# A change to a kernel

A Trainium2 kernel in raw Bass. Each change is traced through the code before it is run; then its result is given, and at the end why.

## The inputs

From the reference program:

~~~python
kernel_name = 'mk_adaln_d1_jaxref_r4_6a21e9'
~~~

The reference program's inputs, by name, type and shape:

~~~text
L0_attn_x: float32 [8, 512, 256]
L0_attn_wq: float32 [256, 256]
L0_attn_bq: float32 [256]
L0_attn_wk: float32 [256, 256]
L0_attn_bk: float32 [256]
L0_attn_wv: float32 [256, 256]
L0_attn_bv: float32 [256]
L0_attn_wo: float32 [256, 256]
L0_attn_bo: float32 [256]
L0_ffn_shared_up: float32 [2, 128, 256]
L0_ffn_shared_down: float32 [2, 256, 128]
L0_ffn_routed_up: float32 [16, 128, 256]
L0_ffn_routed_down: float32 [16, 256, 128]
L0_ffn_router_w: float32 [16, 256]
L0_c: float32 [8, 256]
L0_wmod: float32 [256, 1536]
~~~

## The kernel

This version passes the check below. Parts that the changes do not touch are left out, as marked.

~~~python
import concourse.bass as bass
from concourse import mybir
from contextlib import ExitStack
F32 = mybir.dt.float32
F16 = mybir.dt.float16
U32 = mybir.dt.uint32
I32 = mybir.dt.int32
ALU = mybir.AluOpType
ACT = mybir.ActivationFunctionType
AX = mybir.AxisListType
B, S, D = 8, 512, 256
H, DH = 16, 16
E, NSH, NEX = 128, 2, 18
NR, TOPK = NEX - NSH, 4
P = 128
TT = S // P
DC = D // P
G, GH = 4, 4
U = GH * TT
NGELU = 3
VW = DH + 1
NW, WL = 8, 2 * DC * NEX * E // 8
NST = 3
VROW = 2 * -(-(H * VW + P // 4 - VW) // 2)
EPS = 1e-5
SCALE = DH ** -0.5
MINGATE = 0.25
SETS = [0, 5, 10, 14, 18]
SETLEN = 5
NG = B * G
V_KINDS = ("max", "maxT", "oT", "wo", "v", "logit", "gateT")
R_KINDS = ("warm", "first", "exp", "onT", "h1T", "qk", "h2T", "up")
AUG = (16 * 14, 16 * 12)
SKIPPED = {"qk": 2}
F_KINDS = ("first", "onT", "h1T", "qk", "h2T")
NV, NRB = 3, 3
WARM = 2
PER = {"max": 64, "maxT": 4, "exp": 64, "oT": 4, "onT": 2, "wo": 2, "v": 2, "logit": 1, "gateT": 1,
       "h1T": 2, "first": 8, "qk": 4, "h2T": 2, "up": NEX, "pv": 16, "down": NEX * TT}
FIRST, LIGHT = -1, 6
BESIDE = {("stats1", 0): (-5, 14.04), ("rows1", 0): (-5, 18.48), ("x_pre", 0): (-6, 22.95), ("h1T", 0): (-4, 2.15),
# ... lines 42 to 53 left out
MOVED = {("qk", 2, 1): (1, 7.0), ("gates_in", 3, 7): (36, 21.86), ("qk", 0, 7): (24, 14.63), ("oT", 0, 0): (4, 3.87),
# ... lines 55 to 91 left out
HEAD = [("x_pre", 0, 1), ("h1T", 0, 0), ("h1T", 1, 0), ("late", 0, 0), ("first", 0, 0), ("first", 1, 0), ("first", 2, 0), ("first", 3, 0)]
EARLY = {("first", 4): 3.35, ("first", 5): 5.32, ("first", 6): 9.51, ("first", 7): 11.99, ("qk", 2): 11.62, ("qk_out",
    2): 9.19, ("qk", 3): 14.45, ("qk_out", 3): 14.0, ("qk_in", 2): 17.67, ("qk_in", 3): 19.56, ("v", 0): 15.41, ("v",
    1): 23.64, ("wsplit", 0): 22.7, ("wsplit", 1): 29.22, ("wsplit", 2): 30.16, ("mods", 0): 1.78, ("stage", 3):
    17.74, ("stage", 4): 22.4, ("stage", 5): 22.71}
SPLITS = [(0, 3), (0, 7), (0, 11), (2, 11), (3, 9)]
LEAD = {"light": (12, 0, 6), "full": (2, 0, 0), "first": (8, 6, 12)}
MOST = {"max": [0.32, 0.65, 3.42, 5.98, 7.42, 8.23, 12.51, 13.14], "exp": [0.72, 3.47, 5.81, 7.1, 9.55, 13.0, 13.8,
    15.73], "down": [0, 2.79, 6.26, 9.87, 13.06], "up": [16.68, 17.34, 18.49, 19.57, 29.9], "gated": [16.17, 19.89,
    22.01, 22.6, 27.23], "hi": [17.39, 23.59, 24.93, 29.04, 29.84], "turn": [17.05], "early": [22.64, 26.67, 26.83,
    26.96, 28.36, 28.39, 28.39, 28.97], "pv": [22.48, 28.87, 28.87, 29.9], "ahead": [24.49, 25.43, 25.66, 27.37,
    28.33, 29.9, 29.9, 29.9], "oraw": [29.9]}
SECOND = {"max": [2.09, 3.9, 5.22, 7.37, 9.06, 11.24, 12.82, 13.56], "exp": [0, 3.46, 5.22, 7.23, 9.34, 11.29, 12.87,
    15.24], "down": [0, 4.08, 7.43, 10.95, 12.97], "up": [17.03, 17.86, 22.64, 24.69, 29.9], "gated": [17.37, 20.17,
    22.87, 23.65, 29.48], "hi": [19.69, 25.89, 27.99, 28.18, 29.8], "turn": [17.17], "early": [15.04, 18.8, 19.32,
    21.0, 25.24, 25.39, 28.32, 29.9], "pv": [13.31, 27.3, 29.13, 29.9], "ahead": [21.78, 23.7, 24.08, 24.62, 27.06,
    28.14, 29.34, 29.88], "oraw": [29.9]}
THIRD = {"max": [0.97, 2.42, 4.65, 7, 9, 10.72, 13, 17.03], "exp": [0, 3.1, 4.63, 7.28, 8.64, 10.33, 12.8, 13.48],
    "down": [0.73, 4.44, 7.42, 10.89, 14.47], "up": [17.05, 17.72, 17.91, 18.77, 20.58], "gated": [10.96, 11.03,
    19.14, 21.46, 26.35], "hi": [19.53, 23.7, 24.47, 24.82, 25.34], "turn": [18.11], "early": [18.55, 19.47, 22.25,
    23.73, 23.9, 27.16, 27.58, 29.27], "pv": [24.75, 27.39, 28.71, 29.9], "ahead": [23.07, 24.49, 28.79, 28.8, 29.05,
    29.9, 29.9, 29.9], "oraw": [29.9]}
LAST = {"max": [0, 0, 2.82, 5.76, 8.69, 10.15, 11.68, 14.81], "exp": [0, 4.02, 6.19, 7.18, 8.81, 11.54, 13.3, 14.45],
    "down": [0.07, 4.79, 7.45, 10.55, 13.42], "up": [17.94, 18.66, 20.01, 23.5, 23.86], "gated": [18.57, 22.62, 23.01,
    23.83, 29.9], "hi": [19.39, 20.09, 23.75, 25.88, 28.32], "turn": [18.62], "early": [3.14, 3.43, 3.43, 3.43, 3.43,
    3.43, 3.73, 6.35], "pv": [27.17, 28.58, 28.64, 29.3], "ahead": [24.5, 25.6, 25.83, 28.38, 28.65, 29.39, 29.66,
    29.9], "oraw": [29.9]}
LIGHTLY = {"max": [0.21, 4.43, 6.94, 8.16, 9.89, 10.98, 12.98, 16.09], "exp": [2.43, 6.87, 6.93, 10.71, 11.03, 15.35,
    15.53, 18.13], "down": [5.92, 16.23, 20.07, 22.1, 27.3], "up": [0, 0, 4.8, 5.4, 11.34], "gated": [6.43, 7.44,
    17.78, 20.93, 24.17], "hi": [22.3, 24.1, 24.62, 29.61, 29.69], "turn": [24.35], "early": [21.07, 26.22, 29.43,
    29.54, 29.9, 29.9, 29.9, 29.9], "pv": [15.6, 21.1, 24.41, 29.08], "ahead": [15.1, 22.68, 24.4, 24.43, 25.03,
    26.88, 27.08, 28.67], "oraw": [29.36]}
AFTER = {"max": [0, 0, 0, 0, 6.46, 6.95, 10.67, 18.38], "exp": [0, 0.39, 0.39, 0.39, 0.56, 0.77, 2.35, 3.85], "down":
    [1.44, 8.44, 11.69, 17.88, 20.57], "up": [1.16, 2.97, 6.83, 15.66, 19.46], "gated": [6.13, 11.36, 13.81, 19.34,
    25.51], "hi": [11.91, 14.18, 21.59, 24.96, 26.4], "turn": [25.08], "early": [16.37, 27.54, 28.58, 29.19, 29.19,
    29.32, 29.9, 29.9], "pv": [4.79, 4.85, 11.03, 22.23], "ahead": [10.9, 14.69, 17.13, 17.38, 20.84, 20.84, 21.45,
    25.77], "oraw": [10.47]}
OPENING = {"max": [0.19, 0.36, 3.65, 5.27, 5.85, 7.22, 9.78, 10.31], "exp": [4.14, 11.77, 16.24, 18.67, 18.83, 22.19,
    26.42, 28.11], "down": [2.29, 6.8, 10.99, 14.94, 20.03], "up": [24.53, 25.56, 27.44, 27.44, 27.78], "gated": [0,
    0, 0, 2.85, 12.72], "hi": [17.36, 22.83, 25.12, 28.25, 29.9], "turn": [26.7], "early": [14.92, 17.49, 18.59,
    22.96, 24.39, 26.61, 27.21, 29.9], "pv": [29.9, 29.9, 29.9, 29.9], "ahead": [26.9, 27.34, 28.16, 28.57, 29.48,
    29.9, 29.9, 29.9], "oraw": [15.64]}
TURN_BY_SCALAR = (0, 1)
PLACES = [MOST, SECOND, THIRD, LAST, LIGHTLY, AFTER, OPENING]
def by_scalar(item):
    kind, n, b = item
    return kind in ("maxT", "oraw") and b == 0 or kind == "maxT" and n in TURN_BY_SCALAR
def downs_before_final(n, b):
    return NEX * TT if n else NEX * TT - (2 if b < B - 1 else 2 * (NEX - SETS[3]))
def act_slot(b, c):
    return (NEX * b + c) % SETLEN
def group(kind, g):
    return [(kind, g % G * U + u, g // G) for u in range(U)] if 0 <= g < NG else []
def pairs(items):
    return [items[k:k + 2] for k in range(0, len(items), 2)]
def lead(g):
    return LEAD["first" if g == FIRST else "light" if g + 1 < LIGHT else "full"]
def slot(g, put):
    at = PLACES[6 if g == FIRST else 4 if g < LIGHT else 5 if g >= NG else g % G]
    before = lead(g - 1) if g > FIRST else (0, 0, 0)
    done, _, begun = before
    maxima, exps = pairs(group("max", g + 1)[done:]), pairs(group("exp", g)[begun:])
    ahead, early = pairs(group("max", g + 2)[:lead(g)[0]]), pairs(group("exp", g + 1)[:lead(g)[2]])
    turn = [("maxT", (g + 1) % G, (g + 1) // G)] if 0 <= g + 1 < NG else []
    ups = [(c, b) for b in range(B) for k in range(4) if 4 * b + 6 + k == g for c in range(SETS[k], SETS[k + 1])]
    downs = [(c, b) for b in range(B) for k in range(4) if 4 * b + 7 + k == g for c in range(SETS[k], SETS[k + 1])]
    if g < LIGHT:
        cut = len(ahead) - lead(g)[1] // 2
        for k, items in enumerate(maxima + [turn] * len(turn) + ahead[:cut]):
            put(at["max"][8 * k // (len(maxima) + len(turn) + cut)] + .01 * k, *items)
        ahead = ahead[cut:]
    else:
        for k, items in enumerate(maxima):
            put(at["max"][8 - len(maxima) + k], *items)
        put(at["turn"][0], *turn)
    for k, items in enumerate(exps):
        put(at["exp"][8 * k // len(exps)] + .01 * k, *items)
    for k, (c, b) in enumerate(downs):
        for t in range(TT):
            apart = 50 * (t // 2) if b == B - 1 and c >= SETS[3] else 0
            put(at["down"][k] + .8 * t + apart, ("down", TT * c + t, b))
    for k, (c, b) in enumerate(ups):
        put(at["up"][k], ("up", c, b))
        put(at["gated"][k], ("gated", c, b))
        put(at["hi"][k], ("act_hi", c, b))
    for k, items in enumerate(early):
        put(at["early"][k], *items)
    for k, items in enumerate(ahead):
        put(at["ahead"][k], *items)
    if 0 <= g < NG:
        for kc in range(TT):
            put(at["pv"][kc], ("pv", g % G * TT + kc, g // G))
        put(at["oraw"][0], ("oraw", g % G, g // G))
def plan():
    spots = []
    def put(g, place, *items):
        spots.extend((30 * g + place, len(spots) + k, item) for k, item in enumerate(items))
    for (kind, n), (at, usual) in BESIDE.items():
        for b in range(B):
            g, place = MOVED.get((kind, n, b), (at + 4 * b, usual))
            if b > 0 or kind not in ("x_pre", "stats1", "rows1", "h1T", "qk", "qk_out", "qk_in", "no_max", "v"):
                if (kind, n, b) not in HEAD:
                    put(g, place, (kind, n, b))
    for (kind, n), place in EARLY.items():
        put(FIRST, place, (kind, n, 0))
    for n, (g, place) in enumerate(SPLITS):
        put(g, place, ("wsplit", n + 3, 0))
    put(0, 0, ("stage", 6, 0), ("stage", 7, 0))
    for g in range(FIRST, NG + 7):
        slot(g, lambda place, *items: put(g, place, *items))
    return HEAD + [item for _, _, item in sorted(spots)]
PLAN = plan()
def ring(kinds, banks, lent=0):
    found, order, held, user = {}, list(range(banks)), [], {banks: ("setup", banks, 0)}
    for item in PLAN:
        values = kinds is V_KINDS and item[0] == "pv" and item[1] % TT == 0
        if lent and item == ("v", 1, 0):
            order.insert(0, banks)
        if lent and item == ("up", 0, 0):
            order.remove(banks)
        if item[0] in kinds or values:
            n = [n for n in order if n not in held][0]
            found[item] = n, user.get(n)
            user[n] = item
            order.remove(n)
            order.append(n)
            held += [n] * values
        if item[0] == "oraw" and kinds is V_KINDS:
            n = held.pop()
            order.remove(n)
            order.append(n)
    return found, user.get(banks)
def rings():
    banks, lent = {}, []
    for kinds, number in ((V_KINDS, NV), (R_KINDS, NRB)):
        found, last = ring(kinds, number, 1)
        banks.update(found)
        lent.append(last)
    return banks, lent, ring(F_KINDS, 2)[0]
RINGS, LAST_LENT, F_RING = rings()
def wait(eng, sem, per, b, k):
    value = b * per + k
    if isinstance(value, int) and value <= 0:
        return
    eng.wait_ge(sem, value)
def block_kernel(nc, x, c_t, wmod, wqkvo, bqk_in, bv, bo, w_up, w_down, router, out):
    q_d = nc.dram_tensor("q_parts", (2, DC, P, S), F16, kind="Internal").ap()
    k_d = nc.dram_tensor("k_parts", (2, DC, P, S), F16, kind="Internal").ap()
    gmod_d = nc.dram_tensor("gate_mods", (B, 2 * D), F32, kind="Internal").ap()
    gate_d = nc.dram_tensor("gates_by_expert", (NR, S), F32, kind="Internal").ap()
    ctx = ExitStack()
    with ctx:
        def sb(name, shape, dt=F32):
            return ctx.enter_context(nc.sbuf_tensor(name, shape, dt))
        def sem(name):
            return ctx.enter_context(nc.semaphore(name))
# ... lines 248 to 252 left out
        wr = [sb(f"router_{n}", [P, DC, NR], F16) for n in ("hi", "lo")]
        wu = [sb(f"up_{n}", [P, DC, NEX * E], F16) for n in ("hi", "lo")]
        wd = [sb(f"down_{n}", [P, NEX, D], F16) for n in ("hi", "lo")]
        bqk = sb("bqk", [P, 4])
        bv_all = sb("bv_all", [P, D])
# ... lines 258 to 273 left out
        o_raw = sb("o_raw", [P, G, S])
        act = [sb(f"act_{n}", [P, SETLEN, S], F16) for n in ("hi", "lo")]
        gelu = sb("gelu", [P, NGELU, S])
        gates = sb("gates", [P, 8, S])
# ... lines 278 to 294 left out
        ident_wide = probs[:, 10, :]
        wide = [gelu[:, 0:2, :].rearrange("p a n -> p (a n)").bitcast(F16).rearrange("p (k n) -> p k n", k=4), act[1][:, 0:4, :]]
        pick = probs[:, 14, 0:12].rearrange("p (k w) -> p k w", w=2)
        shift = probs[:, 15, 0:16].rearrange("p (n k w) -> p n k w", n=2, w=2)
# ... lines 299 to 303 left out
        VB = [ctx.enter_context(nc.psum_tensor(f"vector_bank{n}", [P, S], F32)) for n in range(NV)]
        RB = [ctx.enter_context(nc.psum_tensor(f"scalar_bank{n}", [P, S], F32)) for n in range(NRB)]
        DB = [ctx.enter_context(nc.psum_tensor(f"down_bank{n}", [P, S], F32)) for n in range(2)]
        def heads_of(row):
            return row[:, 0:H * VW].rearrange("p (h w) -> p h w", h=H)[:, :, 1:VW]
        def four_times(row):
            return row.rearrange("p (h r d) -> p h r d", r=4, d=DH)
        def first_heads(weights):
            return weights[:, 0:P].rearrange("p (h d) -> p h d", d=DH).unsqueeze(2).broadcast_to([P, 8, 4, DH])
        def piece(parts, n):
            part = parts[n // (NW // 2)]
            flat = part[:].rearrange("p a n -> p (a n)")
            n = n % (NW // 2)
            return flat[:, WL * n:WL * (n + 1)]
        made = {k: sem(f"made_{k}") for k in PER}
        taken = {k: sem(f"taken_{k}") for k in PER}
        s_const = sem("constants_ready")
        s_w4, s_mod_in = [sem("wqk_loaded"), sem("wvo_loaded")], [sem("mod0_loaded"), sem("mod1_loaded")]
# ... lines 322 to 340 left out
        s_ehi, s_gated, s_elo = sem("expert_hi_made"), sem("expert_gated"), sem("expert_lo_made")
        s_fin, s_sum, s_out = sem("experts_times_gb"), sem("experts_added"), sem("out_stored")
        s_wide, s_rep = [sem("first_weights_hi"), sem("first_weights_lo")], sem("identity_spread")
        s_pick, s_pickT = sem("row_choices"), sem("biases_by_row")
        s_aug0, s_aug1 = sem("first_score_operand_constants"), sem("other_operand_constants")
        block = ctx.enter_context(nc.Block())
        def bank(item):
            return (RB + DB[1:] if item[0] in R_KINDS else VB + DB[:1])[RINGS[item][0]]
        def wait_taken(eng, user):
            if user:
                kind, n, b = user
                if kind == "setup":
                    eng.wait_ge(s_setup_v, 5)
                elif kind == "pv":
                    wait(eng, taken["pv"], G, b, n // TT + 1)
                elif kind != "warm":
                    wait(eng, taken[kind], PER[kind], b, n + 1 - SKIPPED.get(kind, 0))
        def wait_bank(eng, item):
            wait_taken(eng, RINGS[item][1])
        def wait_f(eng, item):
            if F_RING[item][1]:
                kind, n, b = F_RING[item][1]
                wait(eng, made_lo[kind], PER[kind], b, n + 1 - SKIPPED.get(kind, 0))
        @block.sync
        def _(sp):
            def stage(n):
                if n >= NST:
                    sp.wait_ge(s_wlo, n - NST + 1)
                src = w_up[P * (n // 2):P * (n // 2 + 1), WL * (n % 2):WL * (n % 2 + 1)] if n < NW // 2 else \
                    w_down[:, WL * (n - NW // 2):WL * (n - NW // 2 + 1)]
                sp.dma_start(w_st[:, n % NST, :], src).then_inc(s_wst[n % NST], 16)
# ... lines 372 to 385 left out
            for kind, n, b in PLAN:
# ... lines 387 to 400 left out
                elif kind == "qk_in":
                    m, t = divmod(n, 2)
                    if n == (2 if b == 0 else 0) and b < 2:
                        sp.wait_ge(s_aug0, 2)
                        sp.wait_ge(s_aug1, 2 + 2 * TT)
                    wait(sp, s_qkst[t], 64, b, 32 * m)
                    wait(sp, made["exp"], 64, b - 1, 0)
                    wait(sp, made["max"], 64, b - 1, 0)
                    for odd in range(2):
                        for row, part in ((0, 0), (16, t == 0), (48, t)):
                            src = (q_d, k_d)[t][int(part), m].rearrange("(p two d) t -> two d p t", two=2, d=DH)[odd]
                            at = 64 * odd + row
                            sp.dma_start((qa, ka)[t][at:at + DH, 4 * m:4 * m + 4, :], src).then_inc(s_aug[m], 16)
                elif kind == "no_max":
                    if b < 2:
                        sp.wait_ge(s_aug0, 2)
                        sp.wait_ge(s_aug1, 2 + 2 * TT)
                    wait(sp, made["exp"], 64, b - 1, 0)
                    for odd in range(2):
                        at = 64 * odd + 32
                        sp.dma_start(qa[at:at + 1, :, :], qa[at + 1:at + 2, :, :]).then_inc(s_aug[0], 16)
                elif kind == "gates_out":
                    wait(sp, taken["gateT"], 1, b, 1)
# ... lines 424 to 439 left out
                elif kind == "gb":
                    wait(sp, s_fin, 2, b, 0)
                    sp.dma_start(gb_all[:, 0, :], gmod_d[b, D:2 * D].partition_broadcast(P)).then_inc(s_gb, 16)
                elif kind == "ga":
# ... lines 444 to 454 left out
        def _(pool):
# ... lines 456 to 466 left out
            def power(b, m, r, s_stats, s_rs):
                wait(pool, s_stats, 12, b, 8)
                pool.tensor_scalar(r[:], m[:, :, 1], EPS, None, ALU.add).then_inc(s_rs, 1)
                wait(pool, s_rs, 2, b, 1)
                pool.tensor_tensor(r[:], r[:], minus_half[:], ALU.pow).then_inc(s_rs, 1)
# ... lines 472 to 474 left out
            def lo_part(kind, n, b, hi, lo, s_lo):
                wait(pool, taken[kind], PER[kind], b, n + 1 - SKIPPED.get(kind, 0))
                pool.tensor_tensor(lo, f_ring[:, F_RING[kind, n, b][0], :], hi, ALU.subtract).then_inc(s_lo, 1)
            for item in PLAN:
# ... lines 479 to 497 left out
                elif kind == "first":
                    pair, w = divmod(n, 2)
                    wait(pool, taken[kind], PER[kind], b, n + 1)
                    pool.tensor_tensor((q_aug, k_aug)[w][0][:, pair, :], f_ring[:, F_RING[item][0], :], act[0][:, n % SETLEN, :],
                                       ALU.add).then_inc(s_first, 1)
# ... lines 503 to 513 left out
                elif kind == "final" and b < B - 1:
                    wait(pool, s_fin, 2, b, n + 1)
                    xs = x_post[:, 2 * n:2 * n + 2, :]
                    pool.tensor_tensor(xs, xs, rows[:, 2 * n:2 * n + 2, :], ALU.add).then_inc(s_sum, 1)
                elif kind == "act_hi":
                    wait(pool, s_ehi, NEX, b, n + 1)
                    if n < NSH:
                        wait(pool, taken["up"], NEX, b, n + 1)
                    c = act_slot(b, n)
                    pool.tensor_tensor(act[1][:, c, :], gelu[:, n % NGELU, :], act[0][:, c, :],
                                       ALU.subtract).then_inc(s_elo, 1)
        @block.scalar
        def _(scalar):
# ... lines 527 to 535 left out
            def split_out(item, src, hi, func, **how):
                f = f_ring[:, F_RING[item][0], :]
                scalar.activation(hi, src, func, **how)
                wait_f(scalar, item)
                scalar.activation(f, src, func, **how).then_inc(taken[item[0]], 1)
            for item in PLAN:
# ... lines 542 to 546 left out
                elif kind == "wsplit":
                    scalar.wait_ge(s_wst[n % NST], 16 * (n // NST + 1))
                    scalar.activation(piece((wu[0], wd[0]), n), w_st[:, n % NST, :], ACT.Copy).then_inc(s_whi, 1)
                elif kind == "act_hi" and n >= NSH:
                    wait(scalar, made["down"], NEX * TT, b, (n + 1 - SETLEN) * TT)
                    wait(scalar, s_gated, NR, b, n - NSH + 1)
                    scalar.activation(act[0][:, act_slot(b, n), :], gelu[:, n % NGELU, :], ACT.Copy).then_inc(s_ehi, 1)
                if kind == "oraw" and by_scalar(item):
                    wait(scalar, made["oT"], 4, b, 0)
                    wait(scalar, made["pv"], G * TT, b, TT * (n + 1))
                    scalar.activation(o_raw[:, n, :], bank(("pv", n * TT, b))[:], ACT.Copy).then_inc(taken["pv"], 1)
                elif kind == "maxT" and by_scalar(item):
                    wait(scalar, made["maxT"], 4, b, n + 1)
                    for j in range(GH):
                        at = 32 + 64 * (j % 2)
                        ins = scalar.activation(q_aug[b % 2][at:at + 1, 2 * n + j // 2, :],
                                                bank(item)[:].bitcast(F16)[32 * j:32 * j + 1, 0:S], ACT.Copy)
                    ins.then_inc(taken["maxT"], 1)
                if kind not in R_KINDS or kind == "warm":
                    continue
                src = bank(item)
                wait(scalar, made[kind], PER[kind], b, n + 1 - SKIPPED.get(kind, 0))
                if kind == "exp":
                    g, kc = n // U, n % U // GH
# ... lines 571 to 573 left out
                    if n % GH == 0:
                        wait(scalar, made["pv"], G * TT, b, (g - 1) * TT + kc + 1)
                    scalar.activation(probs[:, n % U, :], src[:], ACT.Exp, scale=SCALE).then_inc(taken[kind], 1)
                elif kind == "h1T":
                    if n == 0:
                        if b == 0:
                            scalar.wait_ge(s_mod0, 2)
                        wait(scalar, made["v"], 2, b, 0)
                    split_out(item, src[:], h1[0][:, n, :], ACT.Identity, bias=mods[:, b, n:n + 1], scale=mods[:, b, 2 + n:3 + n])
                elif kind == "first":
# ... lines 584 to 595 left out
                elif kind == "onT":
                    wait(scalar, made["up"], NEX, b - 1, 0)
                    wait(scalar, made["logit"], 1, b - 1, 0)
                    split_out(item, src[:], z[0][:, n, :], ACT.Copy)
                elif kind == "h2T":
                    if n == 0:
                        if b == 0:
                            scalar.wait_ge(s_setup_v, 2)
                        wait(scalar, made["wo"], 2, b, 2)
                    split_out(item, src[:], z[0][:, n, :], ACT.Identity, bias=mods[:, b, 4 + n:5 + n], scale=mods[:, b, 6 + n:7 + n])
                elif kind == "up":
                    wait(scalar, s_elo, NEX, b, n - NGELU + 1)
                    if n < NSH:
                        wait(scalar, made["down"], NEX * TT, b, (n + 1 - SETLEN) * TT)
                        scalar.activation(act[0][:, act_slot(b, n), :], src[:], ACT.Gelu).then_inc(s_ehi, 1)
                    scalar.activation(gelu[:, n % NGELU, :], src[:], ACT.Gelu).then_inc(taken[kind], 1)
        @block.vector
        def _(dve):
            def ln_stats(src, st, m, s_ln, b, ready, per, k):
                wait(dve, ready, per, b, k)
                for t in range(TT):
                    dve.bn_stats(st[:, t, 0:6], src[:, t, :]).then_inc(s_ln, 1)
                for t in range(TT):
                    wait(dve, s_ln, 12, b, t + 1)
                    dve.bn_aggr(m[:, t, :], st[:, t, 0:6]).then_inc(s_ln, 1)
            def ln_rows(dst, src, m, r, s_ln, s_rs, b):
                wait(dve, s_rs, 2, b, 2)
                for t in range(TT):
                    dve.tensor_scalar(dst[:, t, :], src[:, t, :], m[:, t, 0:1], r[:, t:t + 1],
                                      ALU.subtract, ALU.mult).then_inc(s_ln, 1)
# ... lines 626 to 639 left out
            dve.wait_ge(s_silu, 1)
            dve.tensor_scalar(silu_t, silu_t, 1.0, None, ALU.add).then_inc(s_silu, 1)
            dve.wait_ge(s_silu, 2)
            dve.reciprocal(silu_t, silu_t).then_inc(s_silu, 1)
# ... lines 644 to 649 left out
            for n, add in ((0, 0.0), (2, 1.0)):
                dve.tensor_scalar(mods[:, :, n:n + 2], made_mods[:, :, n:n + 2], add, None, ALU.add).then_inc(s_mod0, 1)
            for m in range(2):
                lo4, hi4 = (w4[k][:, 2 * m:2 * m + 2].rearrange("p w c n -> p (w c n)") for k in (1, 0))
# ... lines 654 to 667 left out
            for item in PLAN:
# ... lines 669 to 671 left out
                if kind == "late":
                    dve.wait_ge(s_setup_mm, 2)
                    for n, add in ((4, 0.0), (6, 1.0)):
                        dve.tensor_scalar(mods[:, :, n:n + 2], made_mods[:, :, n:n + 2], add, None, ALU.add).then_inc(s_setup_v, 1)
                    g = DB[1][0:B, 0:2 * D]
                    dve.wait_ge(s_setup_mm, 3)
# ... lines 678 to 692 left out
                elif kind == "rows1" and b > 0:
                    wait(dve, made["h1T"], 2, b, 0)
                    ln_rows(rows1, x_pre, mv[0], rstd[0], s_ln1, s_rs1, b)
                elif kind == "stats2":
# ... lines 697 to 729 left out
                elif kind == "final":
                    if n == 0:
                        wait(dve, s_gb, 16, b, 16)
                        wait(dve, made["h2T"], 2, min(b + 1, B - 1), 2)
                    wait(dve, made["down"], NEX * TT, b, downs_before_final(n, b))
                    part = rows[:, 2 * n:2 * n + 2, :]
                    dve.tensor_tensor(part, DB[n][:].rearrange("p (t d) -> p t d", t=2),
                                      gb_all[:, 0:1, :].broadcast_to([P, 2, D]), ALU.mult).then_inc(s_fin, 1)
                    if b == B - 1:
                        wait(dve, s_fin, 2, b, n + 1)
                        xs = x_post[:, 2 * n:2 * n + 2, :]
                        dve.tensor_tensor(xs, xs, part, ALU.add).then_inc(s_sum, 1)
                elif kind == "gated" and n >= NSH:
                    g = gelu[:, n % NGELU, :]
                    quarter, rest = divmod(n - NSH, 4)
                    if rest == 0:
                        wait(dve, s_gld[quarter % 2], 32, b, 16 * (quarter // 2 + 1))
                    wait(dve, taken["up"], NEX, b, n + 1)
                    dve.tensor_tensor(g, g, gates[:, (n - NSH) % 8, :], ALU.mult).then_inc(s_gated, 1)
                elif kind == "oraw" and not by_scalar(item):
                    wait(dve, made["oT"], 4, b, 0)
                    wait(dve, made["pv"], G * TT, b, TT * (n + 1))
                    dve.tensor_copy(o_raw[:, n, :], bank(("pv", n * TT, b))[:]).then_inc(taken["pv"], 1)
                if kind not in V_KINDS or by_scalar(item):
                    continue
                src = bank(item)
                done = taken[kind]
                wait(dve, made[kind], PER[kind], b, n + 1)
                if kind == "max":
                    u = n % U
                    at = 32 * (u // 8 * 2 + u % 2)
                    dve.tensor_reduce(neg_max[:, (u // 2) % TT, at:at + 1],
                                      src[:], AX.X, ALU.max, negate=True).then_inc(done, 1)
                elif kind == "maxT":
                    for j in range(GH):
                        at = 32 + 64 * (j % 2)
                        ins = dve.tensor_copy(q_aug[b % 2][at:at + 1, 2 * n + j // 2, :], src[:].bitcast(F16)[32 * j:32 * j + 1, 0:S])
                    ins.then_inc(done, 1)
                elif kind == "oT":
                    o = src[:].rearrange("p (h w) -> p h w", h=H)
                    if n == 0:
                        wait(dve, made["h2T"], 2, b, 0)
                        wait(dve, s_sum, 2, b - 1, 0)
                    dve.reciprocal(rsum[:, n % 2, :], o[:, :, 0]).then_inc(s_on, 1)
# ... lines 774 to 781 left out
                elif kind == "v":
                    if n == 0:
                        dve.wait_ge(s_aug1, 2 + 2 * TT)
                        wait(dve, made["pv"], G * TT, b - 1, 0)
                    by_head = bv_all[:].rearrange("p (h w) -> p h w", h=H)
                    for t in range(2):
                        ins = dve.tensor_tensor(heads_of(v_aug[b % 2][:, 2 * n + t, :]),
                                                src[:, t * D:(t + 1) * D].rearrange("p (h w) -> p h w", h=H),
                                                by_head, ALU.add)
                    ins.then_inc(done, 1)
                elif kind == "logit":
                    dve.tensor_copy(logits[:].rearrange("p t e -> p (t e)"), src[:, 0:TT * NR]).then_inc(done, 1)
# ... lines 794 to 797 left out
        def _(pe):
            def split_product(dst, pairs):
                terms = [(a, b) for st, mo in pairs for a, b in ((st[0], mo[0]), (st[0], mo[1]), (st[1], mo[0]))]
                for n, (a, b) in enumerate(terms):
                    ins = pe.matmul(dst, a, b, start=n == 0, stop=n == len(terms) - 1)
                return ins
            def modulations(part):
                pe.wait_ge(s_mod_in[min(part, 1)], 16)
                if part < 2:
                    for k, col in list(enumerate((0, D, 3 * D, 4 * D)))[2 * part:2 * part + 2]:
                        for half in range(2):
                            for c in range(DC):
                                o = DB[0][:, (2 * k + half) * B:(2 * k + half + 1) * B]
                                ins = pe.matmul(o, wmod_st[:, c, col + P * half:col + P * half + P], silu[:, c, :],
                                                start=c == 0, stop=c == DC - 1)
                else:
                    for k, col in enumerate((2 * D, 5 * D)):
                        for c in range(DC):
                            ins = pe.matmul(DB[1][0:B, D * k:D * k + D], silu[:, c, :], wmod_st[:, c, col:col + D],
                                            start=c == 0, stop=c == DC - 1)
                ins.then_inc(s_setup_mm, 1)
            pe.wait_ge(s_silu, 4)
            modulations(0)
            pe.wait_ge(s_const, 7)
            def unit(kind, n):
                u = n % U
                if kind == "exp":
                    return (n // U) * 2 + (u // 2) % 2, 64 * (u % 2), u // 4
                return (n // U) * 2 + u // 8, 64 * (u % 2), (u // 2) % TT
            for item in PLAN:
                kind, n, b = item
                if kind == "warm":
                    wait_bank(pe, item)
                    for k in range(WARM):
                        pe.matmul(bank(item)[:], ident16[:], w4[0][:, 0, :, :].rearrange("p c d -> p (c d)"), start=True, stop=True)
                if kind == "late":
                    pe.wait_ge(s_rep, 1)
                    pe.wait_ge(s_small, 64)
                    for pair in range(4):
                        ins = pe.matmul(DB[1][:, 2 * pair:2 * pair + 2], ident_wide[:, P * pair:P * (pair + 1)], bqk[:, 0:4:2], start=True, stop=True)
                    ins.then_inc(s_pickT, 1)
                    pe.wait_ge(s_mod0, 2)
                    modulations(1)
                    pe.wait_ge(s_pick, 9)
                    modulations(2)
                if kind not in PER:
                    continue
                z, qa, ka = z2[b % 2], q_aug[b % 2], k_aug[b % 2]
                if item in RINGS:
                    wait_bank(pe, item)
                    dst = bank(item)
                sig = made[kind]
                if kind in ("max", "exp"):
                    pair, at, t = unit(kind, n)
                    if kind == "max" and b == 0 and n < 32 and n % 8 == 0:
                        pe.wait_ge(s_first, 2 * (n // 8 + 1))
                    elif kind == "max" and n % 32 == 0:
                        wait(pe, s_aug[n // 32], AUG[n // 32], b + n // 32, 0)
                    if kind == "exp" and n % U == 0:
                        wait(pe, taken["maxT"], 4, b, n // U + 1)
                    st, mo = (qa, ka) if kind == "max" else (ka, qa)
                    pe.matmul(dst[:], st[at:at + 64, pair, t * P:(t + 1) * P], mo[at:at + 64, pair, :],
                              start=True, stop=True).then_inc(sig, 1)
                elif kind == "maxT":
                    wait(pe, taken["max"], PER["max"], b, U * (n + 1))
                    d16 = dst[:].bitcast(F16)
                    for t in range(TT):
                        ins = pe.transpose(d16[:, t * P:(t + 1) * P], neg_max[:, t, :], ident16[:])
                    ins.then_inc(sig, 1)
                elif kind == "pv":
                    g, kc = divmod(n, TT)
# ... lines 869 to 871 left out
                    for j in range(GH):
                        h = g * GH + j
                        u = kc * GH + j
                        o = bank(("pv", g * TT, b))[32 * j:32 * j + 32, :]
                        ins = pe.matmul(o, v_aug[b % 2][:, kc, h * VW:h * VW + 32], probs[:, u, :], start=kc == 0, stop=kc == TT - 1)
                    ins.then_inc(sig, 1)
                elif kind == "h1T" or kind == "h2T" or kind == "onT":
                    if n == 0:
                        if kind == "h1T":
                            wait(pe, s_ln1, 12, b, 12)
                        elif kind == "h2T":
                            wait(pe, s_ln2, 12, b, 12)
                        else:
                            wait(pe, taken["oT"], 4, b, 4)
                    a = rows1 if kind == "h1T" else rows
                    for t in range(TT):
                        ins = pe.transpose(dst[:, t * P:(t + 1) * P], a[:, t, n * P:(n + 1) * P], ident[:])
                    ins.then_inc(sig, 1)
                elif kind == "oT":
                    if n == 0:
                        wait(pe, taken["pv"], 4, b, 4)
                    for g in range(G):
                        ins = pe.transpose(dst[:, g * P:(g + 1) * P], o_raw[:, g, n * P:(n + 1) * P], ident[:])
                    ins.then_inc(sig, 1)
                elif kind == "first":
                    if n == 0:
                        pe.wait_ge(s_wide[0], 4)
                        pe.wait_ge(s_wide[1], 4)
                        pe.wait_ge(s_h1lo, 2)
                    pair, w = divmod(n, 2)
                    split_product(dst[:], [([p[:, DC * w + c, P * pair:P * (pair + 1)] for p in wide], [p[:, c, :] for p in h1])
                                           for c in range(DC)]).then_inc(sig, 1)
                elif kind == "qk":
                    if n == 0:
                        wait(pe, s_h1lo, 2, b, 2)
                    m, w = divmod(n, 2)
                    split_product(dst[:], [([p[:, w, c, m * P:(m + 1) * P] for p in w4],
                                            [p[:, c, :] for p in h1]) for c in range(DC)]).then_inc(sig, 1)
                elif kind == "v" or kind == "wo":
                    a = h1 if kind == "v" else z
                    if n == 0 and kind == "wo":
                        wait(pe, s_onlo, 2, b, 2)
                    if n == 0 and kind == "v" and b == 0:
                        pe.wait_ge(s_w4s, 2)
                    for t in range(2):
                        tok = (2 * n + t) * P
                        ins = split_product(dst[:, t * D:(t + 1) * D],
                                            [([p[:, c, tok:tok + P] for p in a],
                                              [p[:, 2 if kind == "v" else 3, c, :] for p in w4]) for c in range(DC)])
                    ins.then_inc(sig, 1)
                elif kind == "logit":
                    wait(pe, s_h2lo, 2, b, 2)
                    for t in range(TT):
                        ins = split_product(dst[:, t * NR:(t + 1) * NR],
                                            [([p[:, c, t * P:(t + 1) * P] for p in z],
                                              [p[:, c, :] for p in wr]) for c in range(DC)])
                    ins.then_inc(sig, 1)
                elif kind == "gateT":
                    wait(pe, s_top, 15, b, 15)
                    for t in range(TT):
                        ins = pe.transpose(dst[0:NR, t * P:(t + 1) * P], chosen[:, t, :], ident[:])
                    ins.then_inc(sig, 1)
                elif kind == "up":
                    if b == 0 and n == 0:
                        pe.wait_ge(s_wlo, NW)
                    split_product(dst[:], [([p[:, c, n * E:(n + 1) * E] for p in wu],
                                            [p[:, c, :] for p in z]) for c in range(DC)]).then_inc(sig, 1)
                elif kind == "down":
                    c, t = divmod(n, TT)
                    if b == 0 and c == 0 and t % 2 == 0:
                        wait_taken(pe, LAST_LENT[t // 2])
                    if c == 0 and t % 2 == 0:
                        wait(pe, s_fin, 2, b - 1, t // 2 + 1)
                    if t % 2 == 0:
                        wait(pe, s_elo, NEX, b, c + 1)
                    o = DB[t // 2][:, (t % 2) * D:(t % 2 + 1) * D]
                    for k, (a, w) in enumerate(((0, 0), (0, 1), (1, 0))):
                        ins = pe.matmul(o, act[a][:, act_slot(b, c), t * P:(t + 1) * P], wd[w][:, c, :],
                                        start=c == 0 and k == 0 and t % 2 == 0,
                                        stop=c == NEX - 1 and k == 2, skip_group_check=True)
                    ins.then_inc(sig, 1)
def kernel(**inputs):
    import numpy as np
    import concourse.bacc as bacc
    from concourse import mybir as mb
    from concourse.bass_utils import run_bass_kernel_spmd as run
    a = {k[3:]: np.asarray(v) for k, v in inputs.items()}
    laid = {
        "x": a["attn_x"], "c_t": a["c"].T, "wmod": a["wmod"],
        "wqkvo": np.stack([a["attn_wq"], a["attn_wk"], a["attn_wv"], a["attn_wo"]]),
        "bqk": np.stack([a["attn_bq"], a["attn_bk"]]).reshape(4, P).T, "bv": a["attn_bv"], "bo": a["attn_bo"],
        "w_up": np.concatenate([a["ffn_shared_up"], a["ffn_routed_up"]]).reshape(NEX * E, D).T,
        "w_down": np.concatenate([a["ffn_shared_down"], a["ffn_routed_down"]]).transpose(2, 0, 1).reshape(E, NEX * D),
        "router": a["ffn_router_w"].T,
    }
    nc = bacc.Bacc("TRN2", target_bir_lowering=False, num_devices=1)
    arrays, args = {}, []
    for name, v in laid.items():
        v = np.ascontiguousarray(v)
        arrays[f"in_{name}"] = v
        args.append(nc.dram_tensor(f"in_{name}", v.shape, mb.dt.from_np(v.dtype), kind="ExternalInput").ap())
    out = nc.dram_tensor("out_0", (B, S, D), mb.dt.float32, kind="ExternalOutput").ap()
    block_kernel(nc, *args, out)
    r = run(nc, [arrays], core_ids=[0])
    return r.results[0]["out_0"]
~~~

## The check

Each version is built for the chip and then run in the instruction-level simulator with its race detector on. The run must end, and the outputs must be finite and agree with the reference within bounds. A version can fail by a data race, a semaphore race, a deadlock, NaN or inf, wrong values, a read of memory that it has not written, or a refusal by the build. The simulator fills memory that was never written with NaN and refuses most reads of bytes that still belong to an earlier tile. The race detector takes semaphore waits and drains, with what follows from them, as order. Queue order serves between TensorE's matmuls and transposes, except in the row-tile case below; on another engine it does not order a compute instruction's write after an earlier compute instruction's read, whatever the distance. It also counts as data races, when nothing orders them, two engines on one PSUM bank and 32-partition quadrant, reads included; two matmuls from different row tiles of one tiling mode into one bank and quadrant; and two Pool instructions in which different Q7 cores both read or both write the same 16 partitions, the cores being counted from each operand's start partition. A wait on an engine's compute instruction covers its earlier compute instructions. Most reads of SBUF or PSUM bytes last written under another tensor's name are refused, padding included.

## Change 1, to the kernel above

~~~diff
--- before.py
+++ after.py
@@ -137,7 +137,22 @@
     kind, n, b = item
     return kind in ("maxT", "oraw") and b == 0 or kind == "maxT" and n in TURN_BY_SCALAR
 def downs_before_final(n, b):
-    return NEX * TT if n else NEX * TT - (2 if b < B - 1 else 2 * (NEX - SETS[3]))
+    return NEX * TT if n or b < B - 1 else NEX * TT - 2 * (NEX - SETS[3])
+def by_rows(c, b):
+    return b < B - 1 or c < SETS[3]
+def parted(items):
+    out, held, last = [], [], None
+    for item in items:
+        held.append(item) if item[0] == "down" and held else out.append(item)
+        while True:
+            if out[-1][0] == "down" and out[-1][1] % TT == 2 and by_rows(out[-1][1] // TT, out[-1][2]) and last == "down":
+                held.insert(0, out.pop())
+                break
+            last = out[-1][0] if out[-1][0] in PER else last
+            if not held or last == "down" and held[0][1] % TT == 2:
+                break
+            out.append(held.pop(0))
+    return out + held
 def act_slot(b, c):
     return (NEX * b + c) % SETLEN
 def group(kind, g):
@@ -169,7 +184,7 @@
     for k, (c, b) in enumerate(downs):
         for t in range(TT):
             apart = 50 * (t // 2) if b == B - 1 and c >= SETS[3] else 0
-            put(at["down"][k] + .8 * t + apart, ("down", TT * c + t, b))
+            put(at["down"][k] + (.8 * t if apart else 1.6 * (t // 2)) + apart, ("down", TT * c + t, b))
     for k, (c, b) in enumerate(ups):
         put(at["up"][k], ("up", c, b))
         put(at["gated"][k], ("gated", c, b))
@@ -199,7 +214,7 @@
     put(0, 0, ("stage", 6, 0), ("stage", 7, 0))
     for g in range(FIRST, NG + 7):
         slot(g, lambda place, *items: put(g, place, *items))
-    return HEAD + [item for _, _, item in sorted(spots)]
+    return HEAD + parted([item for _, _, item in sorted(spots)])
 PLAN = plan()
 def ring(kinds, banks, lent=0):
     found, order, held, user = {}, list(range(banks)), [], {banks: ("setup", banks, 0)}
@@ -938,17 +953,27 @@
                                             [p[:, c, :] for p in z]) for c in range(DC)]).then_inc(sig, 1)
                 elif kind == "down":
                     c, t = divmod(n, TT)
-                    if b == 0 and c == 0 and t % 2 == 0:
-                        wait_taken(pe, LAST_LENT[t // 2])
-                    if c == 0 and t % 2 == 0:
-                        wait(pe, s_fin, 2, b - 1, t // 2 + 1)
+                    if c == 0 and t == 0:
+                        for m in range(2):
+                            if b == 0:
+                                wait_taken(pe, LAST_LENT[m])
+                        wait(pe, s_fin, 2, b - 1, 2)
                     if t % 2 == 0:
                         wait(pe, s_elo, NEX, b, c + 1)
-                    o = DB[t // 2][:, (t % 2) * D:(t % 2 + 1) * D]
-                    for k, (a, w) in enumerate(((0, 0), (0, 1), (1, 0))):
-                        ins = pe.matmul(o, act[a][:, act_slot(b, c), t * P:(t + 1) * P], wd[w][:, c, :],
-                                        start=c == 0 and k == 0 and t % 2 == 0,
-                                        stop=c == NEX - 1 and k == 2, skip_group_check=True)
+                    if by_rows(c, b):
+                        turn = t // 2 ^ c % 2
+                        for k, (a, w) in enumerate(((0, 0), (0, 1), (1, 0))):
+                            for half in range(2):
+                                m, at = half ^ turn, 64 * half
+                                o = DB[m][:, (t % 2) * D:(t % 2 + 1) * D]
+                                tok = (2 * m + t % 2) * P
+                                ins = pe.matmul(o, act[a][at:at + 64, act_slot(b, c), tok:tok + P], wd[w][at:at + 64, c, :],
+                                                start=n == 0 and k == 0, stop=c == NEX - 1 and k == 2 and t > 1, skip_group_check=True)
+                    else:
+                        o = DB[t // 2][:, (t % 2) * D:(t % 2 + 1) * D]
+                        for k, (a, w) in enumerate(((0, 0), (0, 1), (1, 0))):
+                            ins = pe.matmul(o, act[a][:, act_slot(b, c), t * P:(t + 1) * P], wd[w][:, c, :],
+                                            start=False, stop=c == NEX - 1 and k == 2, skip_group_check=True)
                     ins.then_inc(sig, 1)
 def kernel(**inputs):
     import numpy as np
~~~

### Trace

1. The hunks in order.
 - `downs_before_final`: for b<7 both finals now wait 72 downs; for b=7, n=0 it stays 72-8=64.
 - `by_rows` (new): true for b<7, and for c<14 when b=7.
 - `parted` (new): moves "down" items later in PLAN so that another PE item sits between t=1 and t=2.
 - `put(... "down" ...)`: t=0,1 share a place, and t=2,3 sit 1.6 later.
 - `plan`: applies `parted`.
 - PE "down": the waits for both DB banks move to c=0, t=0. The product is split into two 64-row halves, one per DB bank, with bank `m = half ^ turn`. The last four experts of b=7 keep full rows.

2. `downs_before_final`. For c=0..13 of b=7, 56 items fill both banks. Then t=0,1 of c=14..17 give 8 more, so 64 covers everything written to DB[0]. The t=2,3 items of those experts lie 50 places later and write only DB[1]. Other batches wait 72 per batch, which covers both banks. These counts close.

3. Arithmetic of the split.
 - c=0, t=0: `turn`=0, so half 0 (rows 0..63) writes DB[0] with tok 0 and half 1 (rows 64..127) writes DB[1] with tok 256.
 - c=0, t=2: `turn`=1, so half 0 writes DB[1] with tok 256 and half 1 writes DB[0] with tok 0.
 - Each column block therefore gets both halves once per k and c.
 - A middle trip, c=9, t=1: `turn`=1, half 0 writes DB[1] with tok (2+1)*128=384 into columns 256..511, and t=3 supplies the other half.
 - c=17, t=3 with b<7: `turn`=0, and `stop` is set on both banks.
 - Operands are 64 partitions starting at 0 or 64 on both sides, and the output is 128 partitions by 256 fp32 inside one bank. The values and shapes are legal.

4. Flags. `start=n==0 and k==0` fires for half 0 on DB[0] and half 1 on DB[1]. The Trainium skill's PSUM page says such a matmul clears the bits of the whole bank in the quadrants it writes. The t=1 columns then overwrite on clear bits, and t=2,3 add. For b=7, c≥14, `start=False` continues the sums. No partial sum is lost.

5. Waits on the banks. At c=0, t=0, `wait_taken(pe, LAST_LENT[m])` runs for both banks when b=0, and `wait(pe, s_fin, 2, b - 1, 2)` gives 2b afterwards (0 for b=0, 14 for b=7). Both halves of `final` of the batch before are thus finished before either bank is cleared. Each item's increment sits on its last matmul, and a wait on it covers the earlier ones. The move closes.

6. Row tiles meeting in one bank. Within t=0,1 each bank sees one row tile only. From t=3 of c to t=0 of c+1, `turn` is 1^(c%2) and then (c+1)%2, which are equal, so the tiles keep their banks. Between t=1 and t=2 the tiles swap banks. For c=11: t=1 has `turn`=1, and its last matmul is half 1 into DB[0]. For t=2 `turn`=0, and its first matmul is half 0 into DB[0], all four quadrants. The Trainium skill's PSUM page says different row tiles may not access one bank at the same time and that software must synchronise them. The only wait at t=2, `wait(pe, s_elo, NEX, b, c + 1)`, repeats the value already met at t=0, so it orders nothing here. Everything rests on `parted` finding a separator.

7. Does `parted` always find one? A t=2 row item is taken back when `last == "down"`, and it is released after the next item whose kind is in PER and is not "down". One separator then releases the t=2,3 of one expert and t=0,1 of the next, after which `held[0][1] % TT == 2` stops it. So each by-rows expert uses up one separator of its own. At the end `return out + held` flushes the rest with no separator.

8. Count of separators at the end, b=7. Downs of set k lie in slot 4*7+7+k: c=0..4 in 35, 5..9 in 36, 10..13 in 37, 14..17 in 38. From slot 32 on, `group` is empty for max, exp and pv. Ups of set k lie in slot 34+k: 5..9 in 35, 10..13 in 36, 14..17 in 37. AFTER places ups at 1.16, 2.97, 6.83, 15.66, 19.46 and downs at 1.44, 8.44, 11.69, 17.88, 20.57.

9. Could a left-out BESIDE or MOVED line put another PE kind there? `gated` c=2 of b=7 stands in slot 34 and needs gate rows, which come from gateT, which DVE itself copies. With gateT later in PLAN, DVE would block ahead of its own copy. So logit and gateT come earlier. h2T, wo, onT and oT precede logit through `s_h2lo` and the waits behind it; h1T and qk precede the scores, and v precedes pv. Nothing in PER remains after slot 34 but ups and downs.

10. By hand, assuming no backlog from batch 6 (a backlog could only use more separators).
 - Slot 35: up6 at 2.97 separates down0. Down1's t=2 is held until up8 at 15.66, up7 at 6.83 having come before down1. Up9 releases down2 and then down3's t=0,1.
 - Slot 36: up10 releases down3, up11 down4, up12 down5. Up13 at 15.66 releases down6 and then 7's t=0,1.
 - Slot 37: up14 releases down7, up15 down8, up16 down9. Up17 at 15.66 releases down10's t=2,3 and then 11's t=0,1.
 - Held afterwards: 11's t=2,3, then all of 12 and 13, then the full-row tail.
 Even without following the places, only up6..up17, twelve items, follow down0's t=0,1, while fourteen by-rows experts need one each.

11. Finding: no PE item follows up17 to release them, so `return out + held` puts 11's t=2 directly behind 11's t=1, and likewise in 12 and 13. The pair of step 6, rows 64..127 and then rows 0..63 into DB[0], is adjacent with no semaphore between. Queue order does not serve across row tiles of one mode.

12. Do the held downs deadlock first? act_hi 11 of b=7 on ScalarE waits 28 downs, thus 6's t=3, which stands behind up13 on PE. Up13 needs the bank of up10, whose Gelu precedes act_hi 11 in ScalarE's queue. Act_hi 15 waits 44, behind up17, which needs up14, also earlier. Act_hi 16 waits 48, which the flushed 11 supplies. No cycle appears.

13. An earlier doubt: a single max or exp item also counts as a separator, and it is itself a 64-row tile with `start=True` into another bank. Its waits cover earlier bank users, not necessarily down t=1. Whether that suffices is uncertain, and it could only bring the same fault sooner.

14. Weighing: sums, flags, bank hand-over and progress close. The adjacent swap of row tiles in experts 11 to 13 of the last batch is fixed by the plan and independent of timing. The possible fault of step 13 is of the same kind. The forecast is a PSUM conflict reported as a data race.

Verdict before the run: it fails with a data race (chance of passing: 8 in 100).

### Result

The version failed with a data race.

~~~text
PsumBankConflict: PSUM bank conflict (core 0): PE WRITE(down_bank1) and the earlier PE WRITE(down_bank1) both use PSUM bank 7, partitions 0-31, and nothing orders them: the earlier instruction is PE instruction #720 and engine PE is only synchronized with PE instructions through #704. PSUM collision: two Tensor Engine matmuls from different row tiles (stationary operands at SBUF partitions 64 and 0, tiling mode 64x128) write the same PSUM bank quadrant (partitions 0-127 and 0-127) without ordering. The PE array runs different row tiles of one tiling mode concurrently; on trn2 this is NRT error 1004 (PSUM_COLLISION) at 4 or more fp32 columns per matmul and silently wrong sums at 1-2 columns.
Prior Instruction I-7366 :  PE Matmult out=[dt.float32@down_bank1_set+256:[[512, 128], [1, 256]]] in=[dt.float16@down_hi_set+294912:[[4608, 64], [1, 256]], dt.float16@act_lo_set+164224:[[2560, 64], [1, 128]]] start_tensor_calc=False stop_tensor_calc=False tile_size=(64, 128) tile_position=(64, 0)  update:S[made_down]++1
Current Instruction I-7370 :  PE Matmult wait:S[expert_lo_made]>=1 out=[dt.float32@down_bank1_set:[[512, 128], [1, 256]]] in=[dt.float16@down_hi_set:[[4608, 64], [1, 256]], dt.float16@act_hi_set+256:[[2560, 64], [1, 128]]] start_tensor_calc=False stop_tensor_calc=False tile_size=(64, 128) tile_position=(0, 0) 
~~~

## Trying a fix

The operand offsets place both matmuls in expert 0: 294912 = 64*4608, and 164224 = 64*2560 + 384. `expert_lo_made`>=1 makes the batch 0. I-7366 is the last matmul of t=1, half 1, into `down_bank1` columns from 256; I-7370 is the first of t=2, half 0, into columns from 0. `turn = t // 2 ^ c % 2` swaps the row tiles there. PE is synchronized only through #704, so #720 is uncovered: the wait on `s_elo` repeats t=0's value, and `parted` supplies queue distance, not order. Step 13 doubted this; steps 7 and 11 looked only for missing separators. A repair can make each t=2 row item wait for t=1's completion. A wait on `made["down"]` covers both banks and every expert, including 11 to 13 of the last batch; another separator would still order nothing.

~~~diff
--- before.py
+++ after.py
@@ -963,4 +963,6 @@
                     if by_rows(c, b):
                         turn = t // 2 ^ c % 2
+                        if t == 2:
+                            wait(pe, made["down"], NEX * TT, b, n)
                         for k, (a, w) in enumerate(((0, 0), (0, 1), (1, 0))):
                             for half in range(2):
~~~

Row items run in order of n, so 72b+n at t=2 counts exactly through t=1, whose last increment covers the earlier matmuls of both tiles. Those increments precede the wait in PE's own queue, so the wait adds no cycle, and later increments follow it. From t=3 to the next t=0 the tiles keep their banks. What remains is a stall that `parted` or the later `final` may bring through left-out plan lines, and the move to full rows at expert 14. Chance of passing: 83 in 100.

The patched version passed the check.

The run confirms that the wait orders the swap: it cures the fault wherever `by_rows` holds, experts 11 to 13 of the last batch included. The patched version was not run on a chip. PE gives up letting t=2 start before t=1 completes, and the row split and `parted` stay. The stall and the move to full rows that the forecast feared did not fail.

## Why change 1 failed

The deciding rule is in the Trainium skill's PSUM page and in the message alike: queue order does not separate different row tiles of one tiling mode that write one bank and quadrant. Before the change each `down` matmul used all 128 rows, hence one row tile, and queue order served.

A chip is at risk too: the page measured error 1004 for such writes. Whether this separated pair overlaps in time was not run.

The trace in hindsight. The right kind of fault, but placed where it is met last. Step 6 found the bank swap. Its "Everything rests on `parted` finding a separator" is false: `parted` holds a t=2 row item until a separator has come, so one stood between t=1 and t=2 of expert 0, batch 0, and the pair still conflicted. With the swap kept, everything rests on a wait or an explicit drain that covers t=1.

Step 14's adjacent swap in experts 11 to 13 of the last batch is there in the plan, but the run stopped long before it. The result settles step 13's doubt: the separator's waits do not suffice. The flush in steps 7 to 11 recounts correctly (twelve ups, fourteen experts), though step 9 has to infer the left-out placement lines from the queues and waits. The patched version keeps that adjacency, now behind the wait.

To carry over. When matmuls from different row tiles of one tiling mode write the same PSUM bank and quadrant, look for an order, such as a semaphore wait or a drain, that covers the last matmul of the other row tile there; another TensorE item placed in between is not by itself an order.
